# A change to a kernel

A Trainium2 kernel in raw Bass. Each change is traced through the code before it is run; then its result is given, and at the end why.

## The inputs

The reference program's inputs, by name, type and shape:

~~~text
L0_attn_x: float32 [1, 4096, 256]
L0_attn_rms_w: float32 [256]
L0_attn_W_in: float32 [256, 1024]
L0_attn_conv_w: float32 [512, 1, 4]
L0_attn_conv_b: float32 [512]
L0_attn_W_x: float32 [512, 544]
L0_attn_W_dt: float32 [512, 512]
L0_attn_A_log: float32 [512, 16]
L0_attn_W_out: float32 [512, 256]
L0_ffn_w1: float32 [8, 256, 704]
L0_ffn_w3: float32 [8, 256, 704]
L0_ffn_w2: float32 [8, 704, 256]
~~~

## The kernel

This version passes the check below. Parts that the changes do not touch are left out, as marked.

~~~python
import concourse.bass as bass
from concourse import mybir
from contextlib import ExitStack
f32 = mybir.dt.float32
bf16 = mybir.dt.bfloat16
ALU = mybir.AluOpType
ACT = mybir.ActivationFunctionType
def mamba_moe_layer(nc, x, rms_w, W_in, conv_w, conv_b, W_x, W_dt, A_log, W_out, w1, w3, w2, out):
    T, D = x.shape[1], x.shape[2]
    DI, N = A_log.shape
    TAPS = conv_w.shape[2]
    E, _, FF = w1.shape
    P = 128
    TC = T // E
    NT = TC // P
    KD = D // P
    ND = DI // P
    HALO = TAPS - 1
    NG = 2
    GPD = N // NG
    Q = ND * GPD
    NS = Q * NG
    RING = 4
    HC = 4
    LAG = 3
    AHEAD = 3
    SG = 4
    SQ = SG // NG
    DVE_BU = tuple(q for q in range(Q) if q % GPD in (0, 2, 4, 6, 7))
    POOL_BU = tuple(q for q in range(Q) if q not in DVE_BU)
    FT = FF // P
    FR = FF - FT * P
    W = 2 * N
    assert FR * 2 == P and Q % RING == 0 and Q % HC == 0 and TC == 512 and GPD * NG == N and N % SG == 0
    EPS = 1e-5
    ctx = ExitStack()
    with ctx:
        def sb(name, shape, dt=f32):
            return ctx.enter_context(nc.sbuf_tensor(name, shape, dt))
        def pb(name):
            return ctx.enter_context(nc.psum_tensor(name, [P, TC], f32))
        def sem(name):
            return ctx.enter_context(nc.semaphore(name))
# ... lines 44 to 53 left out
        xin = sb("xin", [P, NT, D])
        xT = sb("xT", [P, KD, TC])
        xpre = sb("xpre", [P, ND, HALO + TC])
        hb = sb("hb", [P, FT + 1, TC])
        x1 = sb("x1", [P, NT, D])
        xn2 = xin
        bc_s = hb[0:W, FT, :]
        w_a = sb("w_a", [P, KD * 2 * DI])
        wbc = sb("wbc", [P, ND, W])
        wout = sb("wout", [P, ND, D])
        cdiag = sb("cdiag", [P, ND, TAPS - 1, P])
        w13 = sb("w13", [P, KD, 2, FT * P])
        w13t = sb("w13t", [P, KD, P])
        w2s = sb("w2s", [P, FT + 1, D])
        ident = sb("ident", [P, P])
        a_neg = sb("a_neg", [P, ND, N])
        cw = sb("cw", [P, ND, TAPS])
        cb = sb("cb", [P, ND])
        rw = sb("rw", [P, KD])
        state = sb("state", [P, Q, NG])
        bn = sb("bn", [P, NT, 6])
# ... lines 75 to 81 left out
        taken = sb("taken", [1, 1])
        win = w_a[:, :].rearrange("p (k n) -> p k n", k=KD)
        wc = w_a[:, :].rearrange("p (k n) -> p k n", k=ND)
        win_kept = nc.dram_tensor("win_kept", [P, KD * 2 * DI], f32, kind="Internal")
        wc_kept = nc.dram_tensor("wc_kept", [P, ND * DI], f32, kind="Internal")
        bc_kept = nc.dram_tensor("bc_kept", [W, TC], f32, kind="Internal")
        wx_ld = hb[:, :, :].rearrange("p a b -> p (a b)")[:, 0:ND * (DI + W)].rearrange("p (k n) -> p k n", k=ND)
        wxT = ring[:, :, :, :].rearrange("p r g t -> p (r g) t")[:, 0:ND, :]
        wdt_ld = ring[:, :, :, :].rearrange("p r g t -> p (r g) t")[:, ND:2 * ND, :]
        ubank = pb("ubank")
        ybank = pb("ybank")
        ebank = [pb("ebank0"), pb("ebank1")]
        gbank = [pb(f"gbank{b}") for b in range(4)]
        NB = len(gbank)
        PLAN = [
            (0, "front", "XT", 0, 1.2), (2, "front", "IN", 0, 3.1), (2, "front", "IN", 1, 3.3), (3, "front", "IN", 2, 4.1),
            (3, "front", "IN", 3, 4.3), (4, "back", "YT", 3, 6.4), (5, "front", "CV", 0, 7.2), (6, "front", "CV", 1, 8.2),
            (7, "back", "M", 0, 8.4), (8, "back", "M", 1, 9.3), (9, "front", "CV", 2, 10.2), (10, "front", "CV", 3, 11.2),
            (12, "front", "RES", 0, 14.0), (12, "scan", "YT", 0, 15.3), (13, "front", "RES", 1, 14.1), (13, "front", "RES", 2, 15.0),
            (14, "front", "RES", 3, 15.2), (14, "back", "OXT", 0, 15.4), (15, "front", "BC", 0, 17.2), (16, "back", "GATE", 0, 17.3),
            (16, "back", "GATE", 1, 17.4), (17, "back", "GATE", 2, 18.2), (17, "back", "GATE", 3, 18.4), (18, "back", "GATE", 4, 19.2),
            (18, "back", "TAIL", 0, 23.4), (19, "back", "UP", 0, 21.3), (20, "scan", "YT", 1, 21.4), (20, "back", "UP", 1, 22.2),
            (21, "back", "UP", 2, 22.4), (21, "back", "UP", 3, 23.2), (22, "back", "UP", 4, 23.3), (22, "front", "DT", 0, 24.3),
            (23, "front", "DT", 1, 26.2), (24, "front", "DT", 2, 28.2), (25, "back", "DOWN", 0, 28.4), (27, "back", "DOWN", 1, 30.2),
            (28, "scan", "YT", 2, 30.3), (29, "front", "DT", 3, 32.3)]
        BANKS = {"XT": KD, "OXT": KD}
        USES = [(name, k * BANKS.get(name, 1) + j) for _, _, name, k, _ in PLAN for j in range(BANKS.get(name, 1))]
        PART = {(name, k): part for _, part, name, k, _ in PLAN}
        BANK, USED, out_at = {}, [[] for _ in range(NB)], [0.0] * NB
        for at, _, name, k, until in PLAN:
            for j in range(BANKS.get(name, 1)):
                b = min(range(NB), key=lambda b: out_at[b])
                use = (name, k * BANKS.get(name, 1) + j)
                BANK[use], out_at[b] = b, until
                USED[b].append(use)
        full = [sem(f"full{b}") for b in range(NB)]
        free = [sem(f"free{b}") for b in range(NB)]
        def known(i):
            return isinstance(i, int)
        def has_front(i):
            return not known(i) or i < E - 1
        def has_scan(i):
            return not known(i) or 0 <= i < E
        def has_back(i):
            return not known(i) or i >= 1
        def has_next(i):
            return not known(i) or i < E - 2
        def there(use, i):
            name, k = use
            part = PART[name, k // BANKS.get(name, 1)]
            return {"scan": has_scan, "back": has_back, "front": has_front}[part](i)
        def uses_of(b, i, before=None):
            uses = USED[b] if before is None else USED[b][:before]
            return sum(there(use, i) for use in uses)
        lacking = [2 * len(USED[b]) - uses_of(b, -1) - uses_of(b, 0) for b in range(NB)]
        def nth(i, name, k):
            b = BANK[name, k]
            p = USED[b].index((name, k))
            if known(i):
                return b, lacking[b] + sum(uses_of(b, j) for j in range(-1, i)) + uses_of(b, i, p) + 1
            return b, (i + 1) * len(USED[b]) + p + 1
        def wait_full(e, i, name, k):
            b, n = nth(i, name, k)
            e.wait_ge(full[b], n)
            return gbank[b]
        def wait_read(e, i, name, k):
            b, n = nth(i, name, k)
            e.wait_ge(free[b], n)
        def wait_read_before(e, i, name, k, to):
            if BANK[name, k] != BANK[to]:
                wait_read(e, i, name, k)
        def wait_free(e, i, name, k):
            b, n = nth(i, name, k)
            e.wait_ge(free[b], n - 1)
            return gbank[b]
        def wait_dt(e, c, d):
            wait_read(e, c - 1, "DT", d)
        def filled(ins, name, k):
            ins.then_inc(full[BANK[name, k]], 1)
        def read_out(ins, name, k):
            ins.then_inc(free[BANK[name, k]], 1)
        events = []
        class Event:
            def __init__(self, name, number):
                self.sem, self.number = sem("s_" + name), number
                events.append(self)
            def wait(self, e, c, j=None):
                n = (c + 1) * self.number + (self.number if j is None else j)
                if not known(n) or n > self.number:
                    e.wait_ge(self.sem, n)
            def by(self, ins):
                ins.then_inc(self.sem, 1)
# ... lines 174 to 187 left out
        sr_ok = Event("sr_ok", 1)
        bud_ok = Event("bud_ok", len(DVE_BU))
        bup_ok = Event("bup_ok", len(POOL_BU))
        e_ok = Event("e_ok", NS)
        h_ok = Event("h_ok", NS)
# ... lines 193 to 196 left out
        x1a_ok = Event("x1a_ok", NT)
# ... lines 198 to 200 left out
        xn2_ok = Event("xn2_ok", NT)
        silu_ok = Event("silu_ok", 3)
        def before(tiles, q):
            return sum(t < q for t in tiles)
        def wait_bu(e, c, q):
            if q in POOL_BU:
                bup_ok.wait(e, c, before(POOL_BU, q) + 1)
            else:
                bud_ok.wait(e, c, before(DVE_BU, q) + 1)
        def wait_all_bu(e, c, q):
            bup_ok.wait(e, c, before(POOL_BU, q))
            bud_ok.wait(e, c, before(DVE_BU, q))
        def tile_before(c, q, by):
            return (c, q - by) if q >= by else (c - 1, q - by + Q)
# ... lines 215 to 220 left out
        s_tc = sem("s_tc")
        POOL_CONSTS, DVE_CONSTS = 12, KD + ND * (TAPS - 1)
        spare = (ubank, ybank, *ebank)
        block = ctx.enter_context(nc.Block())
        def rows(t, c):
            return t[0, bass.ds(c * TC, TC), :].rearrange("(b p) d -> p b d", p=P)
        def run(e, table, group=None, first=None, always=False):
            def iteration(i):
                on = {"next": (has_next(i), i + 2), "handed": (not known(i) or i < E, i + 1), "front": (has_front(i), i + 1),
                      "set-up": (known(i) and i == -1, 0), "scan": (has_scan(i), i), "back": (has_back(i), i - 1), "any": (has_front(i) or has_back(i), i + 1)}
                if first and known(i) and i == 0:
                    first(i)
                for q in range(Q):
                    if group and (always or has_scan(i)):
                        group(i, q)
                    for at, part, job in table:
                        if at == q and on[part][0]:
                            job(on[part][1], i)
            for _, part, job in table:
                if part == "next":
                    job(0, -2)
            iteration(-1)
            iteration(0)
            with e.Fori(1, E - 2) as i:
                iteration(i)
            for i in range(E - 2, E + 1):
                iteration(i)
        @block.sync
        def _(e):
            for ev in events:
                e.sem_inc(ev.sem, ev.number)
            for b in range(NB):
                e.sem_inc(full[b], lacking[b])
                e.sem_inc(free[b], lacking[b])
            def load_x(c):
                e.dma_start(xin[:, :, :], rows(x, c)).then_inc(x_in.sem, 16)
            def load_x1(c):
                e.dma_start(x1[:, :, :], rows(x, c)).then_inc(x1_in.sem, 16)
            def load_w13(c):
                for j, w in enumerate((w1, w3)):
                    src = w[bass.ds(c, 1), :, :].rearrange("a (k p) f -> p (a k) f", p=P)
                    e.dma_start(w13[:, :, j, :], src[:, :, 0:FT * P]).then_inc(w13_in.sem, 16)
                    e.dma_start(w13t[:, :, j * FR:(j + 1) * FR], src[:, :, FT * P:FF]).then_inc(w13_in.sem, 16)
            def load_w2(c):
                e.dma_start(w2s[:, 0:FT, :], w2[bass.ds(c, 1), 0:FT * P, :].rearrange("a (k p) d -> p (a k) d", p=P)).then_inc(w2_in.sem, 16)
                e.dma_start(w2s[P - FR:P, FT:FT + 1, :], w2[bass.ds(c, 1), FT * P:FF, :].rearrange("a p d -> p a d")).then_inc(w2_in.sem, 16)
# ... lines 267 to 278 left out
            def load_b(c, g):
                wait_all_bu(e, c - 1, Q - GPD + SQ * (g + 1))
                bc_out.wait(e, c)
                e.dma_start(b_all[:, SG * g:SG * (g + 1), :], bc_kept[SG * g:SG * (g + 1), :].unsqueeze(0).broadcast_to([P, SG, TC])
                            ).then_inc(b_in[g].sem, 16)
            def load_c(c, g):
                ch_ok.wait(e, c - 1, Q - GPD + SQ * (g + 1))
                e.dma_start(c_all[:, SG * g:SG * (g + 1), :], bc_kept[N + SG * g:N + SG * (g + 1), :].unsqueeze(0).broadcast_to([P, SG, TC])
                            ).then_inc(c_in[g].sem, 16)
            def iteration(i):
                if has_scan(i):
                    load_c(i, N // SG - 1)
                if has_front(i):
                    if known(i) and i == -1:
                        wc_in.wait(e, 0)
                        e.dma_start(wc_kept[:, :], w_a[:, :]).then_inc(s_wk, 16)
                        e.wait_ge(s_wk, 32)
                    else:
                        wait_full(e, i, "RES", ND - 1)
                        e.dma_start(w_a[:, :], wc_kept[:, :]).then_inc(wc_in.sem, 16)
                if has_next(i):
                    wait_full(e, i, "XT", KD - 1)
                    if has_back(i):
                        wait_full(e, i, "OXT", KD - 1)
                    load_x(i + 2)
                if has_front(i):
                    wait_read(e, i, "BC", 0)
                    for g in range(N // SG):
                        b_in[g].wait(e, i)
                        c_in[g].wait(e, i)
                    e.dma_start(bc_kept[:, :], bc_s).then_inc(bc_out.sem, 16)
                if has_back(i) and (not known(i) or i < E):
                    wait_full(e, i, "UP", FT - 1)
                    load_w13(i)
                if has_front(i):
                    load_b(i + 1, 0)
                    load_c(i + 1, 0)
                    load_b(i + 1, 1)
                if has_back(i) and (not known(i) or i < E):
                    wait_full(e, i, "DOWN", NT // 2 - 1)
                    load_w2(i)
                if has_next(i):
                    wait_full(e, i, "DT", ND - 1)
                    e.dma_start(w_a[:, :], win_kept[:, :]).then_inc(win_in.sem, 16)
                if has_front(i):
                    load_b(i + 1, 2)
                    load_c(i + 1, 1)
                if has_back(i):
                    wait_read(e, i, "DOWN", NT // 2 - 1)
                    e.dma_start(rows(out, i - 1), x1[:, :, :]).then_inc(stored.sem, 16)
                if has_front(i):
                    load_b(i + 1, 3)
                    load_c(i + 1, 2)
                if has_back(i):
                    stored.wait(e, i - 1)
                    if not known(i) or i < E:
                        load_x1(i)
            e.wait_ge(s_c, KD)
            e.dma_start(win_kept[:, :], w_a[:, :]).then_inc(s_wk, 16)
            for i in range(-1, E + 1):
                iteration(i)
        @block.gpsimd
        def _(e):
            made = [0]
            def step(ins):
                made[0] += 1
                ins.then_inc(s_id, 1)
                e.wait_ge(s_id, made[0])
# ... lines 347 to 358 left out
            def hand_on(c, i):
                if not known(c) or c < E:
                    scales.wait(e, c)
                x1a_ok.wait(e, c - 2)
                kept_ok.by(e.tensor_tensor(kept[:, 1, :, :], kept[:, 0, :, :], zeros, ALU.add))
                kept_ok.wait(e, c, 1)
                if not known(c) or c < E:
                    kept_ok.by(e.tensor_tensor(kept[:, 0, :, :], st[:, 6:8, :], zeros, ALU.add))
            def front(c, i):
                m, v = mv[:, :, 0], mv[:, :, 1]
                stats.wait(e, c)
# ... lines 370 to 378 left out
                scales.by(e.tensor_scalar(st[:, 7, :], st[:, 3, :], 1.0, 1.0, ALU.mult, ALU.add))
            def u_of(d):
                def job(c, i):
                    wait_dt(e, c, d)
                    xs_ok.wait(e, c)
                    ub_ok.wait(e, c - 1, d + 1)
                    u_ok.by(e.tensor_tensor(u[:, d, :], dt_[:, d, :], xs[:, d, :], ALU.mult))
                return job
            def bu(c, q):
                d, n = q // GPD, q % GPD * NG
                u_ok.wait(e, c, d + 1)
                if d == 0:
                    b_in[n // SG].wait(e, c)
                cb, qb = tile_before(c, q, RING)
                ch_ok.wait(e, cb, qb + 1)
                st_ok.wait(e, cb, qb // 2 + 1)
                bup_ok.by(e.tensor_tensor(ring[:, q % RING, :, :], b_all[:, n:n + NG, :],
                                          u[:, d, :].unsqueeze(1).broadcast_to([P, NG, TC]), ALU.mult))
            def group(c, q):
                n = q % GPD * NG
                h_ok.wait(e, c, NG * (q + 1))
                if q < GPD:
                    c_in[n // SG].wait(e, c)
                y_ok.wait(e, c, q + 1 - HC)
                ch_ok.by(e.tensor_tensor(hc[:, q % HC, :, :], ring[:, q % RING, :, :], c_all[:, n:n + NG, :], ALU.mult))
                r = q + AHEAD
                if r < Q and r in POOL_BU:
                    bu(c, r)
                elif r >= Q and r - Q in POOL_BU and has_scan(c + 1):
                    bu(c + 1, r - Q)
            def first(c):
                for q in range(AHEAD):
                    if q in POOL_BU:
                        bu(c, q)
            def back(c, i):
                stats2.wait(e, c)
                xn2_ok.wait(e, c - 1)
                scales2.by(e.tensor_tensor(st2[:, 2, :], mv2[:, :, 0], minus, ALU.mult))
                scales2.by(e.tensor_scalar(st2[:, 0, :], mv2[:, :, 1], 1.0, EPS, ALU.mult, ALU.add))
                scales2.wait(e, c, 2)
                scales2.by(e.tensor_tensor(st2[:, 1, :], st2[:, 0, :], mhalf[:, 0, :], ALU.pow))
                scales2.wait(e, c, 3)
                scales2.by(e.tensor_tensor(st2[:, 3, :], st2[:, 2, :], st2[:, 1, :], ALU.mult))
            table = [(0, "scan", u_of(ND - 1)), (9, "back", back), (21, "handed", hand_on), (22, "next", front),
                     (24, "front", u_of(0)), (26, "front", u_of(1)), (28, "front", u_of(2))]
            run(e, table, group, first=first)
        @block.vector
        def _(e):
            def scale_weights():
                e.wait_ge(s_ld[0], 64)
                win_in.wait(e, 0)
                for k in range(KD):
                    e.tensor_scalar(win[:, k, :], win[:, k, :], rw[:, k:k + 1], None, ALU.mult).then_inc(s_c, 1)
                for d in range(ND):
                    for k in range(TAPS - 1):
                        e.tensor_scalar(cdiag[:, d, k, :], ident[:, :], cw[:, d, k:k + 1], None, ALU.mult).then_inc(s_c, 1)
            def weights_x(c, i):
                e.wait_ge(s_ld[1], 16)
                e.tensor_copy(wbc[:, :, :], wx_ld[:, :, DI:DI + W]).then_inc(s_tc, 1)
                for j in range(ND):
                    e.wait_ge(s_tr, j + 1)
                    e.tensor_copy(wxT[:, j, :], spare[j][:, :]).then_inc(s_tc, 1)
                wait_full(e, i, "RES", ND - 1)
                e.wait_ge(s_wk, 16)
                for k in range(ND):
                    e.wait_ge(s_tr, ND + k + 1)
                    e.tensor_copy(wc[:, k, :], spare[k][:, :]).then_inc(wc_in.sem, 16 // ND)
            def take():
                e.tensor_copy(taken[:, :], ident[0:1, 0:1])
            def row_stats(c, src, tmp, dst, first, second):
                for b in range(NT):
                    last = e.bn_stats(tmp[:, b, :], src[:, b, :])
                first.by(last)
                first.wait(e, c)
                take()
                for b in range(NT):
                    last = e.bn_aggr(dst[:, b, :], tmp[:, b, :])
                second.by(last)
            def x_stats(c, i):
                x_in.wait(e, c)
                stats.wait(e, c - 1)
                scales.wait(e, c - 1)
                row_stats(c, xin, bn, mv, bn_ok, stats)
            def dt_of(d):
                def job(c, i):
                    soft.wait(e, c, 3 * (d + 1))
                    e_ok.wait(e, c - 1, GPD * NG * (d + 1))
                    u_ok.wait(e, c - 1, d + 1)
                    bank = wait_full(e, i, "DT", d)
                    read_out(e.scalar_tensor_tensor(dt_[:, d, :], bank[:, :], 0.0, xpre[:, d, HALO:HALO + TC], ALU.max, ALU.add), "DT", d)
                return job
            def convolved(d):
                def job(c, i):
                    u_ok.wait(e, c - 1, d + 1)
                    bank = wait_full(e, i, "CV", d)
                    read_out(e.scalar_tensor_tensor(xs[:, d, :], xpre[:, d, HALO:HALO + TC], cw[:, d, HALO:TAPS], bank[:, :], ALU.mult, ALU.add),
                             "CV", d)
                return job
            def bu(c, q):
                d, n = q // GPD, q % GPD * NG
                ub_ok.wait(e, c, d + 1)
                if d == 0:
                    b_in[n // SG].wait(e, c)
                cb, qb = tile_before(c, q, RING)
                ch_ok.wait(e, cb, qb + 1)
                st_ok.wait(e, cb, qb // 2 + 1)
                bud_ok.by(e.tensor_tensor(ring[:, q % RING, :, :], b_all[:, n:n + NG, :],
                                          ubank[:, :].unsqueeze(1).broadcast_to([P, NG, TC]), ALU.mult))
            def first(c):
                bu(c, 0)
            def group(c, q):
                wait_bu(e, c, q)
                st_ok.wait(e, c - 1, q // 2 + 1)
                for n in range(NG):
# ... lines 493 to 495 left out
                    h_ok.by(e.tensor_tensor_scan(row, ebank[j % 2][:, :], row, initial=state[:, q, n:n + 1],
                                                 op0=ALU.mult, op1=ALU.add))
                if q + 1 < Q and q + 1 in DVE_BU:
                    bu(c, q + 1)
                elif q + 1 == Q and has_scan(c + 1):
                    bu(c + 1, 0)
            def gated(d):
                def job(c, i):
                    bank = wait_full(e, i, "YT", d)
                    sr_ok.wait(e, c)
                    read_out(e.tensor_tensor(sres[:, d, :], bank[:, :], sres[:, d, :], ALU.mult), "YT", d)
                return job
            def add_rows(name, t, ready):
                def job(c, i):
                    bank = wait_full(e, i, name, t)
                    ready.wait(e, c)
                    two = x1[:, 2 * t:2 * t + 2, :]
                    read_out(e.tensor_tensor(two, two, bank[:, :].rearrange("p (b d) -> p b d", b=2), ALU.add), name, t)
                return job
            def x1_stats(c, i):
                for t in range(NT // 2):
                    wait_read(e, i, "M", t)
                stats2.wait(e, c - 1)
                scales2.wait(e, c - 1)
                row_stats(c, x1, bn2, mv2, bn2_ok, stats2)
            def hidden(f):
                def job(c, i):
                    silu_ok.wait(e, c, 2)
                    bank = wait_full(e, i, "UP", f)
                    read_out(e.tensor_tensor(hb[:, f, :], hb[:, f, :], bank[:, :], ALU.mult), "UP", f)
                return job
            def hidden_tail(c, i):
                silu_ok.wait(e, c, 3)
                bank = wait_full(e, i, "TAIL", 0)
                read_out(e.tensor_tensor(hb[FR:P, FT, :], hb[FR:P, FT, :], bank[FR:P, :], ALU.mult), "TAIL", 0)
            e.wait_ge(s_id, POOL_CONSTS)
            table = [(0, "set-up", lambda c, i: scale_weights()), (14, "set-up", weights_x),
                     (5, "back", gated(ND - 1)), (6, "front", convolved(0)), (7, "front", convolved(1)),
                     (7, "back", add_rows("M", 0, x1a_ok)), (8, "back", add_rows("M", 1, x1a_ok)), (8, "back", x1_stats),
                     (9, "front", convolved(2)), (10, "front", convolved(3)),
                     (14, "scan", gated(0)), (20, "next", x_stats), (20, "scan", gated(1)), (20, "back", hidden(0)),
                     (21, "back", hidden(1)), (21, "back", hidden(2)), (22, "back", hidden(3)), (22, "back", hidden(4)),
                     (22, "back", hidden_tail), (24, "front", dt_of(0)), (25, "front", dt_of(1)), (27, "front", dt_of(2)),
                     (27, "back", add_rows("DOWN", 0, xn2_ok)), (29, "back", add_rows("DOWN", 1, xn2_ok)), (29, "scan", gated(2)),
                     (31, "front", dt_of(ND - 1))]
            run(e, table, group, first=first)
        @block.scalar
        def _(e):
            LOG_EXP = "natural_log_exp_and_others"
            e.preload_act_table_set(LOG_EXP)
            e.wait_ge(s_ld[0], 64)
            e.activation(a_neg[:, :, :], a_neg[:, :, :], ACT.Exp).then_inc(s_ca, 1)
            e.wait_ge(s_ca, 1)
            e.activation(a_neg[:, :, :], a_neg[:, :, :], ACT.Copy, scale=-1.0).then_inc(s_ca, 1)
            e.wait_ge(s_ca, 2)
            e.wait_ge(s_id, POOL_CONSTS)
            def group(c, q):
                d = q // GPD
                wait_dt(e, c, d)
                for n in range(NG):
# ... lines 556 to 558 left out
                    e_ok.by(e.activation(ebank[j % 2][:, :], dt_[:, d, :], ACT.Exp, scale=a_neg[:, d, k:k + 1]))
                if q % 2 == 0 and (q > 0 or not known(c) or c > 0):
                    cs, qs = tile_before(c, q, 2)
                    h_ok.wait(e, cs, NG * (qs + 2))
                    st_ok.by(e.activation(state[:, qs:qs + 2, :], ring[:, qs % RING:qs % RING + 2, :, TC - 1], ACT.Copy))
                if q + 1 < Q and (q + 1) % GPD == 0:
                    u_bank(c, d + 1)
                elif q + 1 == Q and has_scan(c + 1):
                    u_bank(c + 1, 0)
            def u_bank(c, d):
                u_ok.wait(e, c, d + 1)
                bud_ok.wait(e, c, before(DVE_BU, d * GPD))
                ub_ok.by(e.activation(ubank[:, :], u[:, d, :], ACT.Copy))
            def first(c):
                u_bank(c, 0)
            def move(name, k, i, dst, bias=None):
                bank = wait_full(e, i, name, k)
                if bias is None:
                    ins = e.activation(dst, bank[:, :], ACT.Copy)
                else:
                    ins = e.activation(dst, bank[:, :], ACT.Identity, bias=bias)
                read_out(ins, name, k)
            def normal(c, i):
                scales.wait(e, c)
                for b in range(NT):
                    xn_ok.by(e.activation(xin[:, b, :], xin[:, b, :], ACT.Identity,
                                          bias=st[:, 5, b:b + 1], scale=st[:, 2, b:b + 1]))
            def turned(name):
                def job(c, i):
                    for k in range(KD):
                        move(name, k, i, xT[:, k, :])
                return job
            def before_conv(*ds):
                def job(c, i):
                    for d in ds:
                        if not known(c) or c > 0:
                            wait_dt(e, c - 1, d)
                        move("IN", d, i, xpre[:, d, HALO:HALO + TC])
                return job
            def res(*ds):
                def job(c, i):
                    sr_ok.wait(e, c - 1)
                    for d in ds:
                        move("RES", d, i, sres_n[:, d, :])
                return job
            def silus(c, i):
                if not (has_front(i) or has_scan(i)):
                    return
                if has_front(i):
                    wait_read(e, i, "CV", ND - 1)
                    halo_ok.by(e.activation(xpre[:, :, 0:HALO], xpre[:, :, TC:TC + HALO], ACT.Copy))
                e.preload_act_table(ACT.Silu)
# ... lines 611 to 614 left out
                if has_scan(i):
                    wait_read(e, i - 1, "RES", ND - 1)
                    if has_back(i):
                        wait_full(e, i, "M", NT // 2 - 1)
                    sr_ok.by(e.activation(sres[:, :, :], sres_n[:, :, :], ACT.Silu))
                e.preload_act_table_set(LOG_EXP)
            def bc_read(c, i):
                bc_out.wait(e, c - 1)
                bank = wait_full(e, i, "BC", 0)
                read_out(e.activation(bc_s, bank[0:W, :], ACT.Copy), "BC", 0)
            def y_read(d):
                def job(c, i):
                    y_ok.wait(e, c, GPD * (d + 1))
                    if d > 0:
                        wait_full(e, c, "YT", d - 1)
                    elif has_back(c):
                        wait_full(e, c, "YT", ND - 1)
                    yv_ok.by(e.activation(yt[:, :], ybank[:, :], ACT.Copy))
                return job
            def softplus(d):
                def job(c, i):
                    raw, part = wait_full(e, i, "DT", d), xpre[:, d, HALO:HALO + TC]
                    soft.by(e.activation(part, raw[:, :], ACT.Abs))
                    soft.wait(e, c, 3 * d + 1)
                    soft.by(e.activation(part, part, ACT.Exp, scale=-1.0))
                    soft.wait(e, c, 3 * d + 2)
                    soft.by(e.activation(part, part, ACT.Ln, bias=1.0))
                return job
            def residual(c, i):
                x1_in.wait(e, c)
                kept_ok.wait(e, c + 1, 1)
                for b in range(NT):
                    x1a_ok.by(e.activation(x1[:, b, :], x1[:, b, :], ACT.Identity,
                                           bias=kept[:, 1, 0, b:b + 1], scale=kept[:, 1, 1, b:b + 1]))
            def normal2(c, i):
                scales2.wait(e, c)
                for b in range(NT):
                    xn2_ok.by(e.activation(xn2[:, b, :], x1[:, b, :], ACT.Identity,
                                           bias=st2[:, 3, b:b + 1], scale=st2[:, 1, b:b + 1]))
            def gate(*fs):
                def job(c, i):
                    for f in fs:
                        move("GATE", f, i, hb[:, f, :])
                return job
            def tails(c, i):
                bank = wait_full(e, i, "TAIL", 0)
                silu_ok.by(e.activation(hb[FR:P, FT, :], bank[0:FR, :], ACT.Copy))
            def gate_silus(c, i):
                e.preload_act_table(ACT.Silu)
                wait_read(e, i, "GATE", FT - 1)
                silu_ok.by(e.activation(hb[:, 0:FT, :], hb[:, 0:FT, :], ACT.Silu))
                silu_ok.wait(e, c, 1)
                silu_ok.by(e.activation(hb[FR:P, FT, :], hb[FR:P, FT, :], ACT.Silu))
                e.preload_act_table_set(LOG_EXP)
            table = [(1, "front", turned("XT")), (3, "back", y_read(ND - 1)), (3, "front", before_conv(0, 1)),
                     (4, "front", before_conv(2, 3)), (6, "back", residual), (11, "scan", y_read(0)), (12, "back", normal2),
                     (13, "any", silus), (14, "front", res(0, 1)), (15, "front", res(2, 3)), (15, "back", turned("OXT")),
                     (17, "front", bc_read), (17, "back", gate(0, 1)), (18, "back", gate(2, 3)), (19, "scan", y_read(1)),
                     (19, "back", gate(4)), (19, "back", tails), (20, "back", gate_silus), (23, "front", softplus(0)),
                     (25, "front", softplus(1)), (27, "scan", y_read(2)), (27, "front", softplus(2)), (28, "next", normal),
                     (30, "front", softplus(ND - 1))]
            run(e, table, group, first=first)
        @block.tensor
        def _(e):
            def product(out_ap, terms):
                for n, (a, b) in enumerate(terms):
                    last = e.matmul(out_ap, a, b, start=(n == 0), stop=(n == len(terms) - 1))
                return last
            def cols(n):
                return slice(n * P, (n + 1) * P)
            e.wait_ge(s_id, POOL_CONSTS)
            e.wait_ge(s_c, DVE_CONSTS)
            def weights_x(c, i):
                e.wait_ge(s_ld[1], 16)
                for j in range(ND):
                    for k in range(ND):
                        last = e.transpose(spare[j][:, cols(k)], wx_ld[:, k, cols(j)], ident[:, :])
                    last.then_inc(s_tr, 1)
                e.wait_ge(s_ld[2], 16)
                e.wait_ge(s_tc, 1 + ND)
                for k in range(ND):
                    product(spare[k][:, :], [(wxT[:, j, cols(k)], wdt_ld[:, j, :]) for j in range(ND)]).then_inc(s_tr, 1)
                wc_in.wait(e, 0)
                e.wait_ge(s_ld[4], 16)
            def group(i, q):
                c, q = tile_before(i, q, LAG)
                if not has_scan(c):
                    return
                d, k = q // GPD, q % GPD
# ... lines 704 to 706 left out
                for n in range(NG):
                    for b in range(NT):
                        last = e.matmul(ybank[:, cols(b)], hc[:, q % HC, n, cols(b)], ident[:, :], is_transpose=True,
                                        start=(k == 0 and n == 0 and b == 0),
                                        stop=(k == GPD - 1 and n == NG - 1 and b == NT - 1), skip_group_check=True)
                y_ok.by(last)
            def y_turn(d):
                def job(c, i):
                    yv_ok.wait(e, c, d + 1)
                    bank = wait_free(e, i, "YT", d)
                    for b in range(NT):
                        last = e.transpose(bank[:, cols(b)], yt[:, cols(b)], ident[:, :])
                    filled(last, "YT", d)
                return job
            def turn(name, src, done):
                def job(c, i):
                    done.wait(e, c)
                    for k in range(KD):
                        bank = wait_free(e, i, name, k)
                        for b in range(NT):
                            last = e.transpose(bank[:, cols(b)], src[:, b, cols(k)], ident[:, :])
                        filled(last, name, k)
                return job
            def project_in(name, d):
                def job(c, i):
                    if (name, d) == ("IN", 0):
                        win_in.wait(e, c)
                        for k in range(KD):
                            wait_read_before(e, i, "XT", k, ("IN", 0))
                    m = d + (ND if name == "RES" else 0)
                    bank = wait_free(e, i, name, d)
                    filled(product(bank[:, :], [(win[:, k, cols(m)], xT[:, k, :]) for k in range(KD)]), name, d)
                return job
            def convolve(d):
                def job(c, i):
                    wait_read_before(e, i, "IN", d, ("CV", d))
                    bank = wait_free(e, i, "CV", d)
                    filled(product(bank[:, :], [(cdiag[:, d, k, :], xpre[:, d, k:k + TC]) for k in range(TAPS - 1)]), "CV", d)
                return job
            def bc(c, i):
                xs_ok.wait(e, c)
                bank = wait_free(e, i, "BC", 0)
                filled(product(bank[0:W, :], [(wbc[:, k, :], xs[:, k, :]) for k in range(ND)]), "BC", 0)
            def dt_in(d):
                def job(c, i):
                    wc_in.wait(e, c)
                    bank = wait_free(e, i, "DT", d)
                    filled(product(bank[:, :], [(wc[:, k, cols(d)], xs[:, k, :]) for k in range(ND)]), "DT", d)
                return job
            def project(t):
                def job(c, i):
                    wait_read(e, i, "YT", ND - 1)
                    bank = wait_free(e, i, "M", t)
                    for b in range(2):
                        last = product(bank[:, b * D:(b + 1) * D], [(sres[:, k, cols(2 * t + b)], wout[:, k, :]) for k in range(ND)])
                    filled(last, "M", t)
                return job
            def expand(name, f):
                def job(c, i):
                    if (name, f) == ("GATE", 0):
                        w13_in.wait(e, c)
                        for k in range(KD):
                            wait_read_before(e, i, "OXT", k, ("GATE", 0))
                    bank = wait_free(e, i, name, f)
                    filled(product(bank[:, :], [(w13[:, k, int(name == "UP"), cols(f)], xT[:, k, :]) for k in range(KD)]), name, f)
                return job
            def tail(c, i):
                bank = wait_free(e, i, "TAIL", 0)
                filled(product(bank[:, :], [(w13t[:, k, :], xT[:, k, :]) for k in range(KD)]), "TAIL", 0)
            def contract(t):
                def job(c, i):
                    w2_in.wait(e, c)
                    wait_read(e, i, "TAIL", 0)
                    if t == 0:
                        wait_read_before(e, i, "UP", FT - 1, ("DOWN", 0))
                    bank = wait_free(e, i, "DOWN", t)
                    half(bank, 2 * t)
                return job
            def half(bank, b):
                tok = cols(b)
                return product(bank[:, b % 2 * D:(b % 2 + 1) * D], [(hb[:, f, tok], w2s[:, f, :]) for f in range(FT)]
                               + [(hb[FR:P, FT, tok], w2s[FR:P, FT, :])])
            def contract_on(t):
                def job(c, i):
                    filled(half(gbank[nth(i, "DOWN", t)[0]], 2 * t + 1), "DOWN", t)
                return job
            jobs = {"XT": lambda k: turn("XT", xin, xn_ok), "OXT": lambda k: turn("OXT", xn2, xn2_ok), "YT": y_turn,
                    "IN": lambda d: project_in("IN", d), "RES": lambda d: project_in("RES", d), "M": project, "CV": convolve,
                    "GATE": lambda f: expand("GATE", f), "UP": lambda f: expand("UP", f), "TAIL": lambda k: tail,
                    "BC": lambda k: bc, "DT": dt_in, "DOWN": contract}
            table = [(at, part, jobs[name](k)) for at, part, name, k, _ in PLAN]
            table += [(14, "set-up", weights_x), (26, "back", contract_on(0)), (28, "back", contract_on(1))]
            run(e, table, group, always=True)
_INS = ["L0_attn_x", "L0_attn_rms_w", "L0_attn_W_in", "L0_attn_conv_w", "L0_attn_conv_b", "L0_attn_W_x", "L0_attn_W_dt",
        "L0_attn_A_log", "L0_attn_W_out", "L0_ffn_w1", "L0_ffn_w3", "L0_ffn_w2"]
def kernel(**inputs):
    import numpy as _np
    import concourse.bacc as _bacc
    from concourse import mybir as _mybir
    from concourse.bass_utils import run_bass_kernel_spmd as _run
    nc = _bacc.Bacc("TRN2", target_bir_lowering=False, num_devices=1)
    arrays, args = {}, []
    for name in _INS:
        a = _np.ascontiguousarray(inputs[name])
        arrays[f"in_{name}_dram"] = a
        args.append(nc.dram_tensor(f"in_{name}_dram", a.shape, _mybir.dt.from_np(a.dtype), kind="ExternalInput").ap())
    shape = inputs["L0_attn_x"].shape
    args.append(nc.dram_tensor("out_dram", shape, f32, kind="ExternalOutput").ap())
# ... lines 815 to 818 left out
~~~

## The check

Each version is built for the chip and then run in the instruction-level simulator with its race detector on. The run must end, and the outputs must be finite and agree with the reference within bounds. A version can fail by a data race, a semaphore race, a deadlock, NaN or inf, wrong values, a read of memory that it has not written, or a refusal by the build. The simulator fills memory that was never written with NaN and refuses most reads of bytes that still belong to an earlier tile.

## Change 1, to the kernel above

~~~diff
--- before.py
+++ after.py
@@ -94,16 +94,16 @@
         gbank = [pb(f"gbank{b}") for b in range(4)]
         NB = len(gbank)
         PLAN = [
-            (0, "front", "XT", 0, 1.2), (2, "front", "IN", 0, 3.1), (2, "front", "IN", 1, 3.3), (3, "front", "IN", 2, 4.1),
-            (3, "front", "IN", 3, 4.3), (4, "back", "YT", 3, 6.4), (5, "front", "CV", 0, 7.2), (6, "front", "CV", 1, 8.2),
-            (7, "back", "M", 0, 8.4), (8, "back", "M", 1, 9.3), (9, "front", "CV", 2, 10.2), (10, "front", "CV", 3, 11.2),
-            (12, "front", "RES", 0, 14.0), (12, "scan", "YT", 0, 15.3), (13, "front", "RES", 1, 14.1), (13, "front", "RES", 2, 15.0),
-            (14, "front", "RES", 3, 15.2), (14, "back", "OXT", 0, 15.4), (15, "front", "BC", 0, 17.2), (16, "back", "GATE", 0, 17.3),
+            (0, "front", "IN", 0, 1.2), (0, "front", "IN", 1, 1.4), (1, "front", "IN", 2, 2.2), (1, "front", "IN", 3, 2.4),
+            (2, "front", "CV", 0, 4.2), (3, "front", "CV", 1, 5.2), (4, "back", "YT", 3, 5.4), (4, "front", "CV", 2, 6.2),
+            (5, "front", "CV", 3, 7.2), (6, "back", "M", 0, 8.3), (7, "back", "M", 1, 9.3), (10, "front", "RES", 0, 11.2),
+            (10, "front", "RES", 1, 11.4), (11, "front", "RES", 2, 12.2), (11, "front", "RES", 3, 12.4), (12, "scan", "YT", 0, 14.4),
+            (12, "front", "BC", 0, 14.2), (13, "front", "DT", 0, 18.3), (14, "back", "OXT", 0, 15.4), (16, "back", "GATE", 0, 17.2),
             (16, "back", "GATE", 1, 17.4), (17, "back", "GATE", 2, 18.2), (17, "back", "GATE", 3, 18.4), (18, "back", "GATE", 4, 19.2),
-            (18, "back", "TAIL", 0, 23.4), (19, "back", "UP", 0, 21.3), (20, "scan", "YT", 1, 21.4), (20, "back", "UP", 1, 22.2),
-            (21, "back", "UP", 2, 22.4), (21, "back", "UP", 3, 23.2), (22, "back", "UP", 4, 23.3), (22, "front", "DT", 0, 24.3),
-            (23, "front", "DT", 1, 26.2), (24, "front", "DT", 2, 28.2), (25, "back", "DOWN", 0, 28.4), (27, "back", "DOWN", 1, 30.2),
-            (28, "scan", "YT", 2, 30.3), (29, "front", "DT", 3, 32.3)]
+            (18, "back", "TAIL", 0, 23.5), (19, "back", "UP", 0, 21.3), (20, "scan", "YT", 1, 21.5), (20, "back", "UP", 1, 22.2),
+            (21, "back", "UP", 2, 22.4), (21, "back", "UP", 3, 23.2), (22, "back", "UP", 4, 23.4), (23, "front", "DT", 1, 25.3),
+            (24, "front", "DT", 2, 28.2), (25, "back", "DOWN", 0, 28.4), (27, "front", "DT", 3, 32.4), (28, "back", "DOWN", 1, 31.3),
+            (29, "scan", "YT", 2, 31.4), (30, "next", "XT", 0, 31.6)]
         BANKS = {"XT": KD, "OXT": KD}
         USES = [(name, k * BANKS.get(name, 1) + j) for _, _, name, k, _ in PLAN for j in range(BANKS.get(name, 1))]
         PART = {(name, k): part for _, part, name, k, _ in PLAN}
@@ -119,7 +119,7 @@
         def known(i):
             return isinstance(i, int)
         def has_front(i):
-            return not known(i) or i < E - 1
+            return not known(i) or -1 <= i < E - 1
         def has_scan(i):
             return not known(i) or 0 <= i < E
         def has_back(i):
@@ -129,16 +129,16 @@
         def there(use, i):
             name, k = use
             part = PART[name, k // BANKS.get(name, 1)]
-            return {"scan": has_scan, "back": has_back, "front": has_front}[part](i)
+            return {"scan": has_scan, "back": has_back, "front": has_front, "next": has_next}[part](i)
         def uses_of(b, i, before=None):
             uses = USED[b] if before is None else USED[b][:before]
             return sum(there(use, i) for use in uses)
-        lacking = [2 * len(USED[b]) - uses_of(b, -1) - uses_of(b, 0) for b in range(NB)]
+        lacking = [2 * len(USED[b]) - sum(uses_of(b, i) for i in (-2, -1, 0)) for b in range(NB)]
         def nth(i, name, k):
             b = BANK[name, k]
             p = USED[b].index((name, k))
             if known(i):
-                return b, lacking[b] + sum(uses_of(b, j) for j in range(-1, i)) + uses_of(b, i, p) + 1
+                return b, lacking[b] + sum(uses_of(b, j) for j in range(-2, i)) + uses_of(b, i, p) + 1
             return b, (i + 1) * len(USED[b]) + p + 1
         def wait_full(e, i, name, k):
             b, n = nth(i, name, k)
@@ -297,7 +297,7 @@
                         wait_full(e, i, "RES", ND - 1)
                         e.dma_start(w_a[:, :], wc_kept[:, :]).then_inc(wc_in.sem, 16)
                 if has_next(i):
-                    wait_full(e, i, "XT", KD - 1)
+                    wait_full(e, i - 1, "XT", KD - 1)
                     if has_back(i):
                         wait_full(e, i, "OXT", KD - 1)
                     load_x(i + 2)
@@ -420,7 +420,7 @@
                 scales2.wait(e, c, 3)
                 scales2.by(e.tensor_tensor(st2[:, 3, :], st2[:, 2, :], st2[:, 1, :], ALU.mult))
             table = [(0, "scan", u_of(ND - 1)), (9, "back", back), (21, "handed", hand_on), (22, "next", front),
-                     (24, "front", u_of(0)), (26, "front", u_of(1)), (28, "front", u_of(2))]
+                     (18, "front", u_of(0)), (25, "front", u_of(1)), (28, "front", u_of(2))]
             run(e, table, group, first=first)
         @block.vector
         def _(e):
@@ -529,15 +529,14 @@
                 bank = wait_full(e, i, "TAIL", 0)
                 read_out(e.tensor_tensor(hb[FR:P, FT, :], hb[FR:P, FT, :], bank[FR:P, :], ALU.mult), "TAIL", 0)
             e.wait_ge(s_id, POOL_CONSTS)
-            table = [(0, "set-up", lambda c, i: scale_weights()), (14, "set-up", weights_x),
-                     (5, "back", gated(ND - 1)), (6, "front", convolved(0)), (7, "front", convolved(1)),
-                     (7, "back", add_rows("M", 0, x1a_ok)), (8, "back", add_rows("M", 1, x1a_ok)), (8, "back", x1_stats),
-                     (9, "front", convolved(2)), (10, "front", convolved(3)),
-                     (14, "scan", gated(0)), (20, "next", x_stats), (20, "scan", gated(1)), (20, "back", hidden(0)),
-                     (21, "back", hidden(1)), (21, "back", hidden(2)), (22, "back", hidden(3)), (22, "back", hidden(4)),
-                     (22, "back", hidden_tail), (24, "front", dt_of(0)), (25, "front", dt_of(1)), (27, "front", dt_of(2)),
-                     (27, "back", add_rows("DOWN", 0, xn2_ok)), (29, "back", add_rows("DOWN", 1, xn2_ok)), (29, "scan", gated(2)),
-                     (31, "front", dt_of(ND - 1))]
+            table = [(0, "set-up", lambda c, i: scale_weights()), (12, "set-up", weights_x),
+                     (3, "front", convolved(0)), (4, "back", gated(ND - 1)), (4, "front", convolved(1)), (5, "front", convolved(2)),
+                     (6, "front", convolved(3)), (7, "back", add_rows("M", 0, x1a_ok)), (8, "back", add_rows("M", 1, x1a_ok)),
+                     (8, "back", x1_stats), (13, "scan", gated(0)), (17, "front", dt_of(0)), (20, "next", x_stats),
+                     (20, "scan", gated(1)), (20, "back", hidden(0)), (21, "back", hidden(1)), (21, "back", hidden(2)),
+                     (22, "back", hidden(3)), (22, "back", hidden(4)), (22, "back", hidden_tail), (24, "front", dt_of(1)),
+                     (27, "front", dt_of(2)), (27, "back", add_rows("DOWN", 0, xn2_ok)), (30, "back", add_rows("DOWN", 1, xn2_ok)),
+                     (30, "scan", gated(2)), (31, "front", dt_of(ND - 1))]
             run(e, table, group, first=first)
         @block.scalar
         def _(e):
@@ -666,13 +665,13 @@
                 silu_ok.wait(e, c, 1)
                 silu_ok.by(e.activation(hb[FR:P, FT, :], hb[FR:P, FT, :], ACT.Silu))
                 e.preload_act_table_set(LOG_EXP)
-            table = [(1, "front", turned("XT")), (3, "back", y_read(ND - 1)), (3, "front", before_conv(0, 1)),
-                     (4, "front", before_conv(2, 3)), (6, "back", residual), (11, "scan", y_read(0)), (12, "back", normal2),
-                     (13, "any", silus), (14, "front", res(0, 1)), (15, "front", res(2, 3)), (15, "back", turned("OXT")),
-                     (17, "front", bc_read), (17, "back", gate(0, 1)), (18, "back", gate(2, 3)), (19, "scan", y_read(1)),
-                     (19, "back", gate(4)), (19, "back", tails), (20, "back", gate_silus), (23, "front", softplus(0)),
-                     (25, "front", softplus(1)), (27, "scan", y_read(2)), (27, "front", softplus(2)), (28, "next", normal),
-                     (30, "front", softplus(ND - 1))]
+            table = [(1, "front", before_conv(0, 1)), (2, "front", before_conv(2, 3)), (3, "back", y_read(ND - 1)),
+                     (5, "back", residual), (8, "any", silus), (11, "scan", y_read(0)), (11, "front", res(0, 1)),
+                     (12, "front", res(2, 3)), (12, "back", normal2), (14, "front", bc_read), (15, "back", turned("OXT")),
+                     (16, "front", softplus(0)), (17, "back", gate(0, 1)), (18, "back", gate(2, 3)), (19, "scan", y_read(1)),
+                     (19, "back", gate(4)), (19, "back", tails), (20, "back", gate_silus), (23, "front", softplus(1)),
+                     (26, "front", softplus(2)), (27, "scan", y_read(2)), (28, "next", normal), (30, "front", softplus(ND - 1)),
+                     (31, "next", turned("XT"))]
             run(e, table, group, first=first)
         @block.tensor
         def _(e):
@@ -732,7 +731,7 @@
                     if (name, d) == ("IN", 0):
                         win_in.wait(e, c)
                         for k in range(KD):
-                            wait_read_before(e, i, "XT", k, ("IN", 0))
+                            wait_read(e, i - 1, "XT", k)
                     m = d + (ND if name == "RES" else 0)
                     bank = wait_free(e, i, name, d)
                     filled(product(bank[:, :], [(win[:, k, cols(m)], xT[:, k, :]) for k in range(KD)]), name, d)
@@ -795,7 +794,7 @@
                     "GATE": lambda f: expand("GATE", f), "UP": lambda f: expand("UP", f), "TAIL": lambda k: tail,
                     "BC": lambda k: bc, "DT": dt_in, "DOWN": contract}
             table = [(at, part, jobs[name](k)) for at, part, name, k, _ in PLAN]
-            table += [(14, "set-up", weights_x), (26, "back", contract_on(0)), (28, "back", contract_on(1))]
+            table += [(12, "set-up", weights_x), (26, "back", contract_on(0)), (29, "back", contract_on(1))]
             run(e, table, group, always=True)
 _INS = ["L0_attn_x", "L0_attn_rms_w", "L0_attn_W_in", "L0_attn_conv_w", "L0_attn_conv_b", "L0_attn_W_x", "L0_attn_W_dt",
         "L0_attn_A_log", "L0_attn_W_out", "L0_ffn_w1", "L0_ffn_w3", "L0_ffn_w2"]
~~~

### Trace

1. Hunks, in order.
- PLAN: XT moves from slot 0 "front" to slot 30 "next". IN, CV, RES move earlier, BC goes from 15 to 12, DT 0 from 22 to 13, DT 3 to 27. All `gbank` assignments change.
- `has_front` is bounded below. `there`, `lacking`, `nth` count iteration -2 (`full`, `free`).
- Sync: `load_x` waits for XT of `i - 1`.
- Pool: `u_of(0)` 24 to 18, `u_of(1)` 26 to 25.
- Vector table: convolutions, `gated`, `dt_of`, set-up `weights_x` 14 to 12.
- Scalar table: `turned("XT")` to 31 "next", `silus` to 8, `bc_read` to 14, `softplus(0)` to 16, and others.
- Tensor: `project_in` reads XT of `i - 1`; `weights_x` 14 to 12, `contract_on(1)` 28 to 29.

2. Banks, with KD=2, ND=4, FT=5 and the least `out_at` chosen:
- b0: IN0, CV0, CV3, RES1, BC, OXT1, GATE1, GATE4, UP1, UP4, DOWN0, XT0.
- b1: IN1, CV1, M0, RES2, DT0, UP0, UP2, DT1, DOWN1, XT1.
- b2: IN2, YT3, M1, RES3, OXT0, GATE2, TAIL, DT3.
- b3: IN3, CV2, RES0, YT0, GATE0, GATE3, YT1, UP3, DT2, YT2.
CV0 directly follows IN0 in b0 and CV1 directly follows IN1 in b1, so the waits skipped by `wait_read_before` are covered by `wait_free`. CV2 and CV3 change bank and wait for IN explicitly. DOWN0 directly follows UP4.

3. Are the counts right with iteration -2? There `has_front(-2)` is False, scan and back are False and next is True, so only XT counts. `lacking + uses(-2..0)` is 2·len, and the loop formula at i=1 gives 2·len+p+1. They agree. For XT of `i - 1` at i=1 the formula gives len+p+1. The true count adds only the back uses missing after p, of which there are none after XT. It is exact.

4. Are other `i - 1` waits weak on the first loop trip? DT0 in b1 has UP0, UP2 and DOWN1 after it, so its wait is short by 3; DT1 is short by 1; RES3 in b2 is short by 3. DT2 and DT3 are exact. Does this expose `dt_`? Scalar at i=0, q=30 already waits `h_ok.wait(e, cs, NG * (qs + 2))` for tile 29. Vector scans that tile after `dt_of(1)` at 24, so `dt_` 0 and 1 are ordered. `sres_n` goes through scalar `e_ok`, vector `h_ok` and back to scalar. Pool's `u_of(ND - 1)` at q=0 uses DT3, whose count is exact. This closes.

5. xT and xin. OXT overwrites xT at scalar 15 after OXT full, which PE issues at 14, after RES3 at 11. The Trainium skill's TensorE page states that matmuls complete in program order. `turned("XT")` at 31 follows PE 30, after UP4 at 22. `normal2` writes xin after scalar itself waited for XT full in the previous iteration. `load_x(i + 2)` waits for both XT of `i - 1` and OXT. Closed.

6. Prologue: `job(0, -2)` runs x_stats, front, normal, turned, and PE's turn. Scalar's table lists `normal` before `turned`. PE fills XT0 in b0 and XT1 in b1, and IN0 waits for both reads. No cycle appears.

7. Late slots of a middle trip: XT1 at PE 30 waits for DOWN1 to be read, by vector at 30, after `contract_on(1)` at 29. Vector group 30 needs the exponentials of tile 30, issued in scalar group 30, and `bu(31)` needs ch_ok of tile 27. PE's group at 30 already transposed tile 27, so Pool can reach 31. YT2 at 29 follows `y_read(2)` at 27. Sync reaches the win load after DOWN1 and DT3 are full; the next IN waits on `win_in`. No deadlock is found.

8. Early slots: `silus` at 8 needs CV3 read (vector 6) and M1 full (PE 7), and `res` overwrites sres_n only at 11. `softplus(0)` at 16 comes after that CV wait. `bc_read` at 14 writes hb partitions 0..31 from column 2560, while wx_ld ends at 4·544=2176. They do not overlap. `silus` is partly left out; its printed waits suffice for these points.

9. Set-up, i=-1, in order of q. `table += [(12, "set-up", weights_x), ...]` appends after the PLAN jobs, and `run` walks the table in list order within one q. At q=12 PLAN holds `(12, "scan", "YT", 0, 14.4)`, absent at -1, and `(12, "front", "BC", 0, 14.2)`, present. PE therefore runs `bc` first, then `weights_x`. Before the change BC was at 15 and `weights_x` at 14.

10. Does `bc` need anything from set-up? It computes `product(bank[0:W, :], [(wbc[:, k, :], xs[:, k, :]) ...])`. The printed writer of wbc is vector's `e.tensor_copy(wbc[:, :, :], wx_ld[:, :, DI:DI + W]).then_inc(s_tc, 1)`, in its own `weights_x` at q=12. PE's wait for it is `e.wait_ge(s_tc, 1 + ND)`, inside PE's `weights_x`, now after BC.

11. Does another wait order the copy before BC? `xs_ok.wait(e, c)` comes from scalar `silus`, whose printed vector dependency is `wait_read(e, i, "CV", ND - 1)`, reached at vector q=6. The copy comes later on vector's queue. `wait_free` for BC in b0 is met by RES1's read, which scalar does at 11. PE's RES waits reach no vector work after the convolutions; M0 and M1 are absent at -1. PE's start-up waits, `s_id` and `s_c`, precede the copy. Nothing printed carries an edge from the copy to BC.

12. Which symptom? Vector at i=-1 has no group work, so the copy follows `convolved(3)` once `s_ld[1]` reaches 16. BC still waits for the Silu and `xs_ok`, so the copy may well land first in time, giving neither NaN nor wrong numbers. Write and read stay unordered on every schedule, which is what a race detector reports. If the load were late, BC would read wbc before it was written, so G is second.

13. Remaining set-up: DT0 at 13 follows PE's `weights_x` at 12 and waits `wc_in`. Vector's `wc` copies wait for RES3 full (PE 11) and `s_wk` 16. PE's `weights_x` needs vector's at q=12, which needs only RES3, so the set-up does not deadlock.

14. Weighing: bank counts, xT reuse and waits at the wrap hold. The one fault is BC reading `wbc` at i=-1 with no order against vector's copy, since the same-slot tie puts BC before `weights_x`. The forecast is a data race on SBUF `wbc`.

Verdict before the run: it fails with a data race (chance of passing: 5 in 100).

### Result

The version failed with a data race.

~~~text
RaceCondition: Single-core race (core 0)
READ(wbc) without proper synchronization with prior op WRITE(wbc) which is DVE instruction #28, but this READ is only synchronized with DVE instructions through #27.
Prior Instruction I-1585 : DVE TensorCopy wait:S[s_ld1]>=16 out=[dt.float32@wbc_set:[[128, 128], [1, 128]]] in=[dt.float32@hb_set+512:[[3072, 128], [544, 4], [1, 32]]]  update:S[s_tc]++1
Current Instruction I-5082 :  PE Matmult wait:S[free0]>=16 out=[dt.float32@gbank0_set:[[512, 32], [1, 512]]] in=[dt.float32@xs_set:[[2048, 128], [1, 512]], dt.float32@wbc_set:[[128, 128], [1, 32]]] start_tensor_calc=True stop_tensor_calc=False tile_size=(128, 32) tile_position=(0, 0) 
~~~

## Trying a fix

Steps 9 to 11 found this fault. DVE instruction #28, I-1585, is the `wbc` copy that raises `s_tc`. I-5082 is the first matmul of `bc`; its `free0` wait at 16 reaches DVE only through #27, `convolved(3)`. PE's `weights_x` must run before BC within slot 12.

~~~diff
--- before.py
+++ after.py
@@ -794,6 +794,6 @@
                     "GATE": lambda f: expand("GATE", f), "UP": lambda f: expand("UP", f), "TAIL": lambda k: tail,
                     "BC": lambda k: bc, "DT": dt_in, "DOWN": contract}
-            table = [(at, part, jobs[name](k)) for at, part, name, k, _ in PLAN]
-            table += [(12, "set-up", weights_x), (26, "back", contract_on(0)), (29, "back", contract_on(1))]
+            table = [(12, "set-up", weights_x)] + [(at, part, jobs[name](k)) for at, part, name, k, _ in PLAN]
+            table += [(26, "back", contract_on(0)), (29, "back", contract_on(1))]
             run(e, table, group, always=True)
 _INS = ["L0_attn_x", "L0_attn_rms_w", "L0_attn_W_in", "L0_attn_conv_w", "L0_attn_conv_b", "L0_attn_W_x", "L0_attn_W_dt",
~~~

PE now waits for `s_tc` at 5 before BC, so the `wbc` copy is ordered. The risk is a set-up cycle, but vector's `weights_x` needs only the loads, `s_tr`, RES 3 from slot 11 and `s_wk` at 16, none of which needs BC. Slots, banks and counts stay as changed. What remains is a fault in the new plan that the race hid, for instance behind a left-out line. Chance of passing: 84 in 100.

The patched version passed the check.

The run confirms that the set-up order cures the race and closes no cycle; it was not run on a chip. "PE's `weights_x` must run before BC" is too strong: the read needs only a wait that covers the copy. The patch orders more, holding set-up BC behind `wc_in` and `s_ld[4]` too, as the kernel before the change did. The lines that raise `s_ld` and `xs_ok` are left out, so that these waits end rests on the run that passed. Slots, banks and later iterations stay as changed.

## Why change 1 failed

The deciding rule is the Trainium skill's page "Trainium Architecture — The Big Picture": engines run in parallel and synchronize only through semaphores, so PE's read needs a semaphore path from vector's write.

Before the change `weights_x` stood at 14 and BC at 15. PE's queue therefore passed `e.wait_ge(s_tc, 1 + ND)` first. On a chip a late load or copy would let BC read `wbc` before it is written; no run shows how often.

The trace in hindsight. The forecast was right. Steps 9 to 11 decided it, and the bank lists of step 2 recount correctly.

Two side claims are false. Step 1 says that all `gbank` assignments change, but by the rule of the least `out_at` some uses keep their bank, for instance XT 0 and CV 3 in b0, M 0 in b1, and YT 3 and M 1 in b2. Step 13 says vector's `weights_x` "needs only RES3". It also waits for `s_ld[1]`, for `s_tr` up to 8 and for `s_wk`. The five `s_tc` increments that PE needs first come before the RES3 wait, and PE's first transposes need none of them, so no cycle forms.

Step 8 leans on `silus`, which is partly left out. Since the patched version passed with the slots and banks of the change kept, the doubts about short counts, `xT` reuse and deadlock are settled for the simulator. Step 12's guess that the values might come out right was not tested, because the failing run ended at the race.

To carry over. When a scheduled job is moved into or ahead of the slot of a one-time set-up job, or the set-up job is moved, check the order in which the engine now runs the two, within a shared slot as well. Then check that each operand that another engine writes in the set-up still has a semaphore path from that write to its first read.
